# A change to a kernel

A Trainium2 kernel in raw Bass. Each change is traced through the code before it is run; then its result is given, and at the end why.

## The inputs

From the reference program:

~~~python
kernel_name = 'mk_adj_preln_d2_adj_r2_0a3ae3'
_drawn_inputs = setup_inputs
def setup_inputs(seed: int=0):
    np.random.seed(seed)
    _w = jnp.asarray
    def _rec_inputs():
        import jax
        import jax.numpy as jnp
        _gk = jax.random.key(seed)
        x = -9.806e-05 + 1 * jax.random.normal(jax.random.fold_in(_gk, 1), (4096, 64), jnp.float32)
        _a = jax.random.bernoulli(jax.random.fold_in(_gk, 2), 0.000976562, (4096, 4096))
        _a = jnp.logical_or(_a, jnp.swapaxes(_a, -1, -2))
        _a = jnp.logical_or(_a, jnp.eye(4096, dtype=bool))
        adj = _a.astype(jnp.int32)
        return (x, adj)
    x, adj = _rec_inputs()
    def _L0_gnn_setup():
        import jax, jax.numpy as jnp
        import numpy as np
        ALPHA = 0.2
        NEG_BIG = -9000000000000000.0
        key = jax.random.key(seed)
        k1, k2, k3, k4, k5 = jax.random.split(key, 5)
        N, M, F_in, F_out = (4096, 4096, 64, 64)
        item_embs = jax.random.normal(k1, (N, F_in), dtype=jnp.float32)
        entity_embs = jax.random.normal(k2, (M, F_in), dtype=jnp.float32)
        adj = jax.random.randint(k3, (N, M), 0, 2, dtype=jnp.int32)
        W = jax.random.normal(k4, (F_in, F_out), dtype=jnp.float32)
        a = jax.random.normal(k5, (2 * F_out, 1), dtype=jnp.float32)
        return {'item_embs': item_embs, 'entity_embs': entity_embs, 'adj': adj, 'W': W, 'a': a}
    _L0_gnn_all = _L0_gnn_setup()
    _L0_gnn_in = {k: v for k, v in _L0_gnn_all.items() if k in ('entity_embs', 'W', 'a')}
    del _L0_gnn_all
    def _L1_gnn_setup():
        import jax, jax.numpy as jnp
        import numpy as np
        N = 8192
        D = 64
        key = jax.random.key(seed)
        kx, ka = jax.random.split(key)
        x = jax.random.normal(kx, (N, D), dtype=jnp.float32)
        adj = jax.random.randint(ka, (N, N), 0, 2, dtype=jnp.int32)
        return {'x': x, 'adj': adj}
    _L1_gnn_all = _L1_gnn_setup()
    _L1_gnn_in = {k: v for k, v in _L1_gnn_all.items() if k in ()}
    del _L1_gnn_all
    return {'x': x, 'adj': adj, 'L0_gnn_entity_embs': _L0_gnn_in['entity_embs'], 'L0_gnn_W': _L0_gnn_in['W'], 'L0_gnn_a': _L0_gnn_in['a']}
def setup_inputs(seed=0):
    import zlib
    import numpy as np
    out = dict(_drawn_inputs(seed))
    spreads = {}
    factors = {}
    for name, (base, spread) in spreads.items():
        noise = np.random.default_rng([zlib.crc32(name.encode()), seed]).standard_normal(out[name].shape)
        drawn = base * np.exp(spread * noise) if base else spread * noise
        out[name] = jnp.asarray(drawn.astype(out[name].dtype))
    for name, factor in factors.items():
        out[name] = (out[name] * factor).astype(out[name].dtype)
    return out
~~~

## The kernel

This version passes the check below. Parts that the changes do not touch are left out, as marked.

~~~python
from contextlib import ExitStack
import concourse.bass as bass
from concourse import mybir
P = 128
F32 = mybir.dt.float32
BF16 = mybir.dt.bfloat16
# ... lines 7 to 12 stand in the diff
ALPHA = 0.2
EPS = 1e-5
HALF = 512
# ... lines 16 to 22 stand in the diff
SHIFT = 13
# ... lines 24 to 44 stand in the diff
    NP = NH // 2
    NT = M // P
    IT = N // P
    NQ = NT // 4
    first = [sum(HALVES[:b]) for b in range(NB + 1)]
    chunk0 = [f * NQ for f in first]
    NC = chunk0[NB]
    NC_STEPS = [NT * m // 2 for m in HALVES]
    start_of = [sum(NC_STEPS[:b]) for b in range(NB + 1)]
    STEPS_ALL = start_of[NB]
    def width(b):
        return HALVES[b] * HALF
# ... lines 57 to 59 left out
    def single(b):
        return HALVES[b] == 1
    def pair(b):
# ... lines 63 to 72 stand in the diff
        return max(b for b in range(NB) if chunk0[b] <= q)
    def step_of(p):
        b = block_of(p)
# ... lines 76 to 84 stand in the diff
    def read_at(b):
        return sum_at(b, NQ - 1) + 1
# ... lines 87 to 99 left out
    with ctx:
        def sb(name, shape, dt):
            return ctx.enter_context(nc.sbuf_tensor(name, shape, dt))
        def ps(name, shape, dt=F32):
# ... lines 104 to 115 stand in the diff
        enta = sb("enta", [P, NT, D + 1], F32)
        h3 = sb("h3", [P, IT, 3 * D], BF16)
        gtab = sb("gtab", [P, NT, KC], BF16)
        num = sb("num", [P, HALF], F32)
        ta = sb("ta", [P, HALF], F32)
        tm = sb("tm", [P, HALF], F32)
        rs = sb("rs", [P, HALF], F32)
        rows = sb("rows", [P, HALF], F32)
        mats = sb("mats", [P, 5, P], F32)
        eyeb = sb("eyeb", [P, P], BF16)
        onesf = sb("onesf", [P, P], F32)
# ... lines 127 to 147 stand in the diff
        mhalf = sb("mhalf", [P, 2 * SUB], F32)
        rstd0 = sb("rstd0", [P, NP, 2 * SUB], F32)
# ... lines 150 to 156 stand in the diff
        pick = mats[:, 3]
        both = mats[:, 4, 0:D]
        four = mats[:, 4, D:D + 32]
        mean2 = mean.rearrange("p (s d) -> p s d", s=2)[:, :, 0]
        inv = rows[D:P]
# ... lines 162 to 196 stand in the diff
        rowp = pa[:, 3]
        def acc2(b):
            return pb[:, (2, 1)[b % 2]]
        dens = pb[:, 0]
# ... lines 201 to 203 left out
        def bank_s(i):
            return (rowp, turned)[i]
# ... lines 206 to 209 left out
        esums = pb[:, 3, 0:4 * (D + 1)]
        def bank_c(p):
            return pa[:, 1] if p == 0 else pb[:, 3]
        ld_w = sem("ld_w")
# ... lines 214 to 221 stand in the diff
        dve_chain = sem("dve_chain")
        pool_chain = sem("pool_chain")
        arep_ready = sem("arep_ready")
        wrow_ps = sem("wrow_ps")
        wrow_sb = sem("wrow_sb")
        w1_sb = sem("w1_sb")
        w8_ready = sem("w8_ready")
# ... lines 229 to 233 left out
        tb_ready = sem("tb_ready")
# ... lines 235 to 248 left out
        s8_ready = sem("s8_ready")
# ... lines 250 to 252 left out
        um_ready = sem("um_ready")
        vb_ready = sem("vb_ready")
# ... lines 255 to 261 stand in the diff
        den_sb = sem("den_sb")
# ... lines 263 to 268 left out
        a_ready = sem("a_ready")
# ... lines 270 to 284 left out
        own_ready = sem("own_ready")
        piece_done = sem("piece_done")
        part_ready = sem("part_ready")
# ... lines 288 to 293 left out
        OWN = [v for v, (p, j) in enumerate(ORDER) if j // 2 == p]
        def own_at(v):
            return PIECE_AT[v] - 3
# ... lines 297 to 303 stand in the diff
            sp.dma_start(xs[:], xt).then_inc(ld_x, 16)
            for p in range(NP):
                sp.wait_ge(out_ready, p + 1)
                sp.dma_start(out[p], yp[:, p, 0:HALF]).then_inc(out_done, 16)
            sp.wait_ge(out_done, 16 * NP)
        @block.gpsimd
        def _(pool):
            g = nc.gpsimd
            steps = [0]
            def link(ins):
                steps[0] += 1
# ... lines 315 to 349 stand in the diff
            def deviations_first(p):
# ... lines 351 to 361 stand in the diff
            pool.wait_ge(esum_sb, 1)
            def third(k, dst):
                return g.tensor_tensor(dst, esp[:, 0], eyef[:, k:k + 1].to_broadcast([P, D + 1]), ALU.mult)
# ... lines 365 to 376 left out
            g.tensor_tensor(esp[:, 1], esp[:, 1], esum[:, 1], ALU.add).then_inc(esp_ready, 1)
            def deviations(b):
                pool.wait_ge(var_sb, b + 1)
                link(g.tensor_scalar(rstd[:], rstd[:], 1.0, EPS, ALU.mult, ALU.add))
                g.tensor_tensor(rstd[:], rstd[:], mhalf[:], ALU.pow).then_inc(rstd_ready, 1)
# ... lines 382 to 402 stand in the diff
                    if w < PIECES and n == own_at(w):
                        own(w)
            for w in OWN[4:6]:
                own(w)
            deviations(NP - 1)
            for w in OWN[6:]:
                own(w)
        @block.scalar
# ... lines 411 to 431 stand in the diff
            def sums_out(b):
                act.wait_ge(pv_done, start_of[b + 1])
                if single(b):
                    if b == 0:
                        act.wait_ge(esp_ready, 1)
                    sc.copy((tm, rs)[b][:], dens).then_inc(den_sb, 2)
                    sc.copy((ta, num)[b][:], acc2(b)).then_inc(num_sb, 2)
# ... lines 439 to 441 left out
                act.wait_ge(a_ready, p)
# ... lines 443 to 465 left out
            def normed_again(b):
# ... lines 467 to 469 left out
                for c in range(SUB):
                    for s in range(2):
                        k = c * 2 + s
                        e = sc.activation(hh[:, s * SUB + c], turned[:, k * D:(k + 1) * D], ACT.Copy,
                                          scale=rstd[:, k:k + 1])
                e.then_inc(hh_ready, 1)
            def highs(b):
                hh, at = natural(b)
                act.wait_ge(hh_ready, b + 1)
                sc.copy(h3[:, at, 0:D], hh).then_inc(hi_ready, 1)
            def middles(b):
                hh, at = natural(b)
                act.wait_ge(rest_ready, b + 1)
# ... lines 483 to 489 stand in the diff
                sc.activation(h0[:, p], bank_n(p), ACT.Relu).then_inc(x0_relu, 1)
# ... lines 491 to 507 left out
            sc.copy(ta[:, 0:4 * (D + 1)], esums).then_inc(esum_sb, 1)
# ... lines 509 to 523 stand in the diff
                if b >= 1 and jt == 1:
# ... lines 525 to 556 left out
        def _(dve):
            v = nc.vector
            steps = [0]
            def link(ins):
                steps[0] += 1
                ins.then_inc(dve_chain, 1)
                dve.wait_ge(dve_chain, steps[0])
            def normed(p):
                dve.wait_ge(rstd0_ps, p + 1)
                dve.wait_ge(x0_relu, p + 1)
                v.tensor_tensor(h0[:, p], h0[:, p], bank_n(p), ALU.mult).then_inc(h0_ready, 1)
            dve.wait_ge(ld_w, 32)
# ... lines 569 to 580 stand in the diff
            dve.wait_ge(lim_ps, 1)
            link(v.tensor_copy(lim[:, 0:2], turned[:, 3 * P:3 * P + 2]))
            link(v.tensor_tensor(lim[:, 2:3], lim[:, 0:1], lim[:, 1:2], ALU.add))
# ... lines 584 to 589 left out
            link(v.tensor_tensor(kq[:, 3], kq[:, 0], kq[:, 2], ALU.subtract))
            link(v.tensor_scalar(kq[:, 1], kq[:, 3], 0.5, float(STEPS), ALU.add, ALU.mult))
            link(v.tensor_scalar(kq[:, 0], kq[:, 1], ROUND, None, ALU.add))
# ... lines 593 to 608 stand in the diff
                sums = pa[:, k:k + HALVES[b]].rearrange("p k i -> p (k i)").bitcast(I32)
                dve.wait_ge(g_done, (b + 1) * NQ)
                if b >= 1:
                    dve.wait_ge(gt_ps, first[b])
                link(v.tensor_scalar(gmax[:, 0:W], sums, wk[:], None, ALU.min))
                v.scalar_tensor_tensor(out=gmax[:, 0:W], in0=sums, scalar=2.0 ** -23 / SHIFT, in1=gmax[:, 0:W],
                                       op0=ALU.mult, op1=ALU.add).then_inc(gmax_ready, 1)
            def largest(b, h):
                i = h - first[b]
                dve.wait_ge(gt_ps, h + 1)
                v.tensor_reduce(um[:, i * SUB:(i + 1) * SUB], bank_t(i).rearrange("p (c k) -> p c k", k=P),
                                X, ALU.max).then_inc(um_ready, 1)
            def shifts(b):
# ... lines 622 to 655 stand in the diff
                else:
                    dve.wait_ge(den_sb, 2 * (b + 2))
                    link(v.tensor_tensor(inv, inv, rs[D:P], ALU.add))
# ... lines 659 to 674 left out
            def normed_again(b):
# ... lines 676 to 679 left out
                v.tensor_tensor(hh.rearrange("p (s c) d -> p c s d", s=m),
                                turned.rearrange("p (c s d) -> p c s d", c=SUB, d=D)[:, :, s:s + m],
                                rstd[:].rearrange("p (c s) -> p c s", s=2)[:, :, s:s + m].unsqueeze(3).to_broadcast(
                                    [P, SUB, m, D]), ALU.mult).then_inc(hh_ready, 1)
            def rests(b):
                hh, at = natural(b)
                dve.wait_ge(hi_ready, b + 1)
                v.tensor_tensor(hh, hh, h3[:, at, 0:D], ALU.subtract).then_inc(rest_ready, 1)
            def lasts(b):
                hh, at = natural(b)
                dve.wait_ge(mid_ready, b + 1)
                v.tensor_tensor(h3[:, at, 2 * D:3 * D], hh, h3[:, at, D:2 * D], ALU.subtract).then_inc(h_ready, 1)
            def add_part(k):
# ... lines 693 to 706 stand in the diff
                W = width(b)
# ... lines 708 to 727 stand in the diff
                        inverses(b - 2)
# ... lines 729 to 742 left out
                if b + 1 < NB:
# ... lines 744 to 748 left out
                    if jt == SHIFTS[b]:
# ... lines 750 to 756 stand in the diff
            normed_again(NP - 1)
            rests(NP - 1)
            lasts(NP - 1)
            for p in range(NP):
                dve.wait_ge(piece_done, 26 + 2 * p)
                v.scalar_tensor_tensor(out=yp[:, p, 0:HALF], in0=gather(24 + 2 * p), scalar=-1.0, in1=xs[:, p],
                                       op0=ALU.add, op1=ALU.add).then_inc(out_ready, 1)
        @block.tensor
        def _(pe):
# ... lines 766 to 772 stand in the diff
                    pe.wait_ge(var0_sb, p)
                if p >= 2:
                    pe.wait_ge(vx_ready, 1)
                for c in range(SUB):
                    at = (p * SUB + c) * 2
                    mm = t.matmul(rowp[:, at:at + 2], sq0[:, p, c * P:(c + 1) * P], mean2, start=True, stop=True)
                mm.then_inc(var0_ps, 1)
            def deviation(p):
                pe.wait_ge(sd_ready, p + 1)
                pe.wait_ge(x0_relu, p + 1)
                for c in range(SUB):
                    for s in range(2):
                        k = s * SUB + c
                        mm = t.matmul(bank_n(p)[s * D:(s + 1) * D, c * P:(c + 1) * P],
# ... lines 787 to 789 left out
            def s_rows(p):
# ... lines 791 to 801 left out
                for i in range(2):
                    s = i * D
                    t.matmul(bank_s(i), w8[s:s + D], h0[s:s + D, p], start=True, stop=True).then_inc(srow_ps, 1)
            def s_cols(p):
                pe.wait_ge(h0_ready, 1 if p == 0 else NP)
                for c in range(SUB):
                    at = (p * SUB + c) * 2
                    mm = t.matmul(bank_c(p)[:, at:at + 2], h0[:, p, c * P:(c + 1) * P], w8s[:], start=True, stop=True)
                mm.then_inc(s8c_ps, 1)
# ... lines 811 to 817 stand in the diff
                    pe.wait_ge(gmax_ready, b)
# ... lines 819 to 827 stand in the diff
                i = h - first[b]
                pe.wait_ge(gmax_ready, b + 1)
                pe.wait_ge(s8_ready, 2 * (pair(b) + 1))
                if b >= 1:
                    pe.wait_ge(um_ready, first[b])
                for c in range(SUB):
                    mm = t.transpose(bank_t(i)[:, c * P:(c + 1) * P],
                                     gmax[:, i * HALF + c * P:i * HALF + (c + 1) * P], eyef)
                mm.then_inc(gt_ps, 1)
            def v_rows(b, h):
                i = h - first[b]
                pe.wait_ge(vb_ready, b + 1)
                pe.wait_ge(eyeb_ready, 1)
                pe.wait_ge(um_ready, first[b + 1])
                if b == 1:
                    pe.wait_ge(vx_ready, 1)
# ... lines 844 to 850 stand in the diff
                pe.wait_ge(esp_ready, 1)
                pe.wait_ge(lone_ready, b + 1)
                r = lone[:, cols(b)].rearrange("p (s i) -> p s i", i=HALF)
# ... lines 854 to 859 left out
            def combined():
                pe.wait_ge(den_sb, 4)
                pe.wait_ge(vx_ready, first[3])
                for s in range(2):
                    at = D + 32 * s
                    mm = t.matmul(turned[at:at + 32], four, (tm, rs)[s][:], start=True, stop=True, tile_position=(0, at))
# ... lines 866 to 879 left out
            def centred(b):
                pe.wait_ge(c_ready, b + 1)
                t.matmul(turned, centre, xs[:, b], start=True, stop=True).then_inc(xc_ps, 1)
            def variance_again(b):
                pe.wait_ge(sq_ready, b + 1)
                pe.wait_ge(relu_ready, b + 1)
                for c in range(SUB):
                    mm = t.matmul(rowp[:, 2 * c:2 * c + 2], tm[:, c * P:(c + 1) * P], mean2, start=True, stop=True)
                mm.then_inc(var_ps, 1)
                for c in range(SUB):
                    mm = t.transpose(turned[:, c * P:(c + 1) * P], ta[:, c * P:(c + 1) * P], eyef)
                mm.then_inc(hn_ps, 1)
            def neighbours(v, i):
# ... lines 893 to 906 stand in the diff
                        pe.wait_ge(part_ready, VISITS.index(v - 1) + 1)
# ... lines 908 to 911 left out
                for k in range(3):
                    for s in range(2):
                        mm = t.matmul(gather(v)[s * D:(s + 1) * D, :], h3[:, jt, k * D:(k + 1) * D],
# ... lines 915 to 918 left out
                if i == SUB - 1:
                    mm.then_inc(piece_done, 1)
            def column_sums(places):
                for k in places:
                    mm = t.matmul(esums, onesf[:], enta[:, 4 * k:4 * k + 4].rearrange("p t d -> p (t d)"),
                                  start=(k == 0), stop=(k == NT // 4 - 1))
                if NT // 4 - 1 in places:
                    mm.then_inc(esum_ps, 1)
            def centred_first(p):
                if p == 3:
                    pe.wait_ge(esum_sb, 1)
                t.matmul(bank_n(p), centre, xs[:, p], start=True, stop=True).then_inc(x0_ps, 1)
            pe.wait_ge(ld_eye, 16)
            pe.wait_ge(wrow_sb, 1)
            pe.wait_ge(w1_sb, 1)
            pe.wait_ge(m2_ready, 1)
            t.transpose(turned[0:2, 2 * P:3 * P], m2[:, 0:2], eyef).then_inc(m2t_ps, 1)
            pe.wait_ge(d2_ready, 1)
            pe.wait_ge(consts, 5)
            t.matmul(turned[:, 3 * P:3 * P + 2], onesf[0:2, :], d2[:], start=True, stop=True).then_inc(lim_ps, 1)
# ... lines 939 to 967 left out
            for n in range(STEPS_ALL):
# ... lines 969 to 992 left out
                if jt == 0 and b >= 2:
# ... lines 994 to 1000 stand in the diff
                for p, f in NORM.items():
# ... lines 1002 to 1033 left out
def kernel(x, adj, L0_gnn_entity_embs, L0_gnn_W, L0_gnn_a):
# ... lines 1035 to 1037 left out
    N, D = x.shape
    M = adj.shape[1]
# ... lines 1040 to 1049 stand in the diff
    wt = np.asarray(L0_gnn_W).T
    side = np.arange(P) // D
    same = (side[:, None] == side[None, :]).astype(np.float32)
# ... lines 1053 to 1075 left out
~~~

## The check

Each version is built for the chip and then run in the instruction-level simulator with its race detector on. The run must end, and the outputs must be finite and agree with the reference within bounds. A version can fail by a data race, a semaphore race, a deadlock, NaN or inf, wrong values, a read of memory that it has not written, or a refusal by the build. The simulator fills memory that was never written with NaN and refuses most reads of bytes that still belong to an earlier tile.

## Change 1, to the kernel above

~~~diff
--- before.py
+++ after.py
@@ -7,6 +7,8 @@
 FP8 = mybir.dt.float8e4
 I32 = mybir.dt.int32
 U16 = mybir.dt.uint16
+U8 = mybir.dt.uint8
+I8 = mybir.dt.int8
 ALU = mybir.AluOpType
 ACT = mybir.ActivationFunctionType
 X = mybir.AxisListType.X
@@ -16,7 +18,8 @@
 SUB = HALF // P
 HALVES = (1, 1, 2, 2, 2)
 CHUNK = 2048
-RING = 24
+UNIT = 2 * CHUNK
+SLOTS = 28
 YS = 5
 KC = 32
 STEPS = 18
@@ -24,21 +27,21 @@
 BASE = 6
 ROUND = 1.5 * 2.0 ** 23
 FLOOR = 16.0
-COLUMNS = ((0, 1, 2, 3, 4, 5, 6, 7), (0, 1, 2, 3, 4, 5, 6, 7), (2, 3, 4, 5, 6, 7, 0, 1), (4, 5, 6, 7, 0, 1, 2, 3), (6, 7, 0, 1, 2, 3, 4, 5))
+EDGE = 56
+CODE = 256 - EDGE - 48
+SPAN = 46.0
+NONE = 128.0
+STEP = 8.0
 ORDER = ((1, 0), (1, 1), (0, 0), (0, 1), (2, 0), (2, 1), (2, 2), (2, 3), (3, 0), (3, 1), (3, 2), (3, 3),
          (0, 2), (0, 3), (3, 4), (3, 5), (1, 2), (1, 3),
          (0, 4), (0, 5), (1, 4), (1, 5), (2, 4), (2, 5),
          (0, 6), (0, 7), (1, 6), (1, 7), (2, 6), (2, 7), (3, 6), (3, 7))
 PIECE_AT = (49, 53, 59, 63, 70, 74, 79, 83, 88, 92, 96, 100, 104, 108, 112, 116, 120, 124)
 PIECES = len(PIECE_AT)
-DIRECT = (0, 1, 4, 5, 6, 7, 8, 9, 10, 11, 14, 15)
-LOADED = tuple(v for v in range(len(ORDER)) if v not in DIRECT)
 VISITS = (1, 3, 7)
 OPENS = (0, 2, 4, 8, 12, 16, 22)
-PART_AT = (91, 95, 123)
-EDGES = 2
-RINGED = 4
-LOAD_AT = (28, 34, 64, 68)
+PART_AT = (75, 91, 123)
+UNDER_WAY = 11
 def graph_layers(nc, adj_t, xt, ent, w_t, a_cols, eye, out, N, M, D):
     NB = len(HALVES)
     NH = N // HALF
@@ -63,10 +66,6 @@
         return first[b] // 2
     def cols(b):
         return slice(first[b] % 2 * HALF, first[b] % 2 * HALF + width(b))
-    def tile_at(b, jt):
-        return COLUMNS[b][jt // SUB] * SUB + jt % SUB
-    def place(b, j):
-        return COLUMNS[b].index(j)
     def tiles(b):
         return 4 // HALVES[b]
     def block_of(q):
@@ -76,9 +75,29 @@
         return start_of[b] + (p - chunk0[b]) * 2
     def step_past(p):
         return step_of(p) + 2
+    def unit_at(b, u):
+        return chunk0[b] // 2 + u
+    def steps_of(U):
+        b = block_of(2 * U)
+        return start_of[b] + (2 * U - chunk0[b]) * 2
+    def chunks_of(p, j):
+        if p == 0:
+            return chunk0[0] + j, chunk0[1] + j
+        return chunk0[p + 1] + 2 * j, chunk0[p + 1] + 2 * j + 1
+    NU = NC // 2
+    def last_piece(U):
+        return max(v for v, (p, j) in enumerate(ORDER) if 2 * U in chunks_of(p, j) or 2 * U + 1 in chunks_of(p, j))
+    def free_at(U):
+        v = last_piece(U)
+        return max(steps_of(U), PIECE_AT[v] + SUB if v < PIECES else STEPS_ALL)
+    free_first = sorted(range(SLOTS), key=free_at)
+    slot_of = list(range(SLOTS)) + free_first[:NU - SLOTS]
+    def chunk_at(q):
+        return slot_of[q // 2], q % 2 * CHUNK
+    def landed_of(q):
+        return slot_of[q // 2] * 2 + q % 2, 16 * (1 + (q // 2 >= SLOTS))
     def landed_at(q):
-        n = min(24, max(0, int(q * 1.27 - 14.2))) if q < 32 else 0
-        return max(n, step_past(q - RING) + 5) if q >= RING else n
+        return min(24, max(0, int(q * 1.27 - 14.2))) if q < 32 else 2 * (q - 24) + 7
     def sum_at(b, k):
         n = landed_at(chunk0[b] + (k + 1) * HALVES[b] - 1) + (b >= 3)
         return max(n, read_at(b - 1) + 2) if b >= 2 else n
@@ -104,12 +123,11 @@
             return ctx.enter_context(nc.psum_tensor(name, shape, dt))
         def sem(name):
             return ctx.enter_context(nc.semaphore(name))
-        am = sb("am", [P, RING, CHUNK], BF16)
-        edge = sb("edge", [P, EDGES, 2 * CHUNK], FP8)
-        part = sb("part", [P, len(VISITS), HALF], F32)
+        am = sb("am", [P, SLOTS, UNIT], FP8)
+        coded = sb("coded", [P, 2, UNIT], U8)
         yp = sb("yp", [P, YS, 2 * HALF], F32)
         s8b = sb("s8b", [P, 2, 2 * HALF], F32)
-        vx = sb("vx", [P, 2, 2 * HALF], BF16)
+        vx = sb("vx", [P, 2, 2 * HALF], U8)
         gmax = sb("gmax", [P, 2 * HALF], F32)
         xs = sb("xs", [P, NP, HALF], F32)
         h0 = sb("h0", [P, NP, HALF], F32)
@@ -127,21 +145,19 @@
         w8 = sb("w8", [P, P], F32)
         w8s = sb("w8s", [P, 2], F32)
         w1c = sb("w1c", [P, 1], F32)
-        krow = sb("krow", [P, KC], F32)
         wk = sb("wk", [P, 1], F32)
-        unit = sb("unit", [P, 2 * SUB], BF16)
-        wt_sb = sb("wt_sb", [D, 2 * D], F32)
+        half = sb("half", [P, 1], F32)
+        wn = sb("wn", [P, 1], F32)
         a_sb = sb("a_sb", [D, 2], F32)
-        wrow = sb("wrow", [P, D], F32)
         tcol = sb("tcol", [P, NT], F32)
         t8neg = sb("t8neg", [P, NT], F32)
         tbias = sb("tbias", [P, NT], F32)
-        kq = sb("kq", [P, 4, NT], F32)
         pw = sb("pw", [P, NT], I32)
         m2 = sb("m2", [P, 3], F32)
         r2 = sb("r2", [2, 1], F32)
         d2 = sb("d2", [2, 2], F32)
-        lim = sb("lim", [P, 10], F32)
+        lim = sb("lim", [P, 12], F32)
+        delta = sb("delta", [P, 2], F32)
         s8c = sb("s8c", [P, IT], F32)
         esum = sb("esum", [P, 2, D + 1], F32)
         esp = sb("esp", [P, 2, D + 1], BF16)
@@ -150,7 +166,7 @@
         rstd = sb("rstd", [P, 2 * SUB], F32)
         um = sb("um", [P, 2 * SUB], F32)
         vq = sb("vq", [P, 4, 2 * SUB], F32)
-        vb = sb("vb", [P, 3, 2 * SUB], BF16)
+        vb = sb("vb", [P, 2 * SUB], BF16)
         eyef = mats[:, 0]
         centre = mats[:, 1]
         mean = mats[:, 2]
@@ -162,35 +178,31 @@
         lone = rows[0:3].bitcast(BF16)
         turn32 = gmax[D:P, 0:HALF]
         cols32 = turn32.rearrange("p (c k) -> p c k", k=32)[:, :, 0:1]
-        prod = am[:, 18:22].rearrange("p c n -> p (c n)").bitcast(F32)[:, 0:NT * D].rearrange(
-            "p (t d) -> p t d", d=D)
-        arep = am[0:D, 22].bitcast(F32)[:, 0:P]
+        prod = am[:, SLOTS - 2:SLOTS].rearrange("p c n -> p (c n)").bitcast(F32).rearrange("p (t d) -> p t d", d=D)
+        wt_sb = num[0:D, 0:2 * D]
+        arep = num[0:D, 2 * D:2 * D + P]
+        kq = num[:, 256:256 + 4 * NT].rearrange("p (k t) -> p k t", t=NT)
+        wrow = num[:, 384:384 + D]
+        krow = num[:, 448:448 + KC]
+        am_flat = am[:].rearrange("p u n -> p (u n)")
         sq0 = h3[:].rearrange("p t d -> p (t d)").bitcast(F32)[:, 0:NP * HALF].rearrange("p (q i) -> p q i", i=HALF)
-        def chunks_of(p, j):
+        def masks(v, i, s):
+            p, j = ORDER[v]
             if p == 0:
-                return chunk0[0] + place(0, j), chunk0[1] + place(1, j)
-            q = chunk0[p + 1] + 2 * place(p + 1, j)
-            return q, q + 1
-        def ring_chunk(u):
-            return NC - RING + u - RINGED
-        def edges(v):
-            u = LOADED.index(v)
-            if u < RINGED:
-                flat = edge[:, u % EDGES]
+                slot, at = chunk_at(chunk0[s] + j)
+                at += i * HALF
             else:
-                flat = am[:, ring_chunk(u) % RING].bitcast(FP8)
-            if ORDER[v][0] == 0:
-                return flat.rearrange("p (s t i) -> p t s i", s=2, t=SUB)
-            return flat.rearrange("p (t s i) -> p t s i", s=2, t=SUB)
-        def edges_flat(v):
-            u = LOADED.index(v)
-            flat = edge[:, u % EDGES] if u < RINGED else am[:, ring_chunk(u) % RING].bitcast(FP8)
-            return flat.rearrange("p (c n) -> p c n", c=2)
-        def masks(v, i, s):
-            if v in DIRECT:
-                at = i % 2 * 2 * HALF + s * HALF
-                return am[:, chunks_of(*ORDER[v])[i // 2] % RING, at:at + HALF]
-            return edges(v)[:, i, s]
+                slot, at = chunk_at(chunks_of(p, j)[i // 2])
+                at += i % 2 * 2 * HALF + s * HALF
+            return am[:, slot, at:at + HALF]
+        def diagonal(v):
+            p, j = ORDER[v]
+            slot, at = chunk_at(chunk0[j % 2] + j) if p == 0 else chunk_at(chunks_of(p, j)[0])
+            step = HALF + P if p == 0 else 2 * HALF + P
+            at += slot * UNIT + (j % 2 * HALF if p else 0)
+            return am_flat[:, at:at + SUB * step].rearrange("p (i k) -> p i k", k=step)[:, :, 0:P]
+        def part(k):
+            return h0[:, (0, 1, 0)[k]]
         pa = ps("pa", [P, 4, HALF])
         pb = ps("pb", [P, 4, HALF])
         turned = pa[:, 2]
@@ -214,8 +226,7 @@
         ld_eye = sem("ld_eye")
         ld_ent = sem("ld_ent")
         ld_x = sem("ld_x")
-        landed = [sem(f"landed{k}") for k in range(RING)]
-        edges_in = {v: sem(f"edges_in{v}") for v in LOADED}
+        landed = [sem(f"landed{k}") for k in range(2 * SLOTS)]
         out_done = sem("out_done")
         consts = sem("consts")
         eyeb_ready = sem("eyeb_ready")
@@ -255,7 +266,11 @@
         vrow_ps = sem("vrow_ps")
         vx_ready = sem("vx_ready")
         lone_ready = sem("lone_ready")
-        am_ready = sem("am_ready")
+        coded_ready = sem("coded_ready")
+        wn_ps = sem("wn_ps")
+        wn_sb = sem("wn_sb")
+        wn_ready = sem("wn_ready")
+        part_added = sem("part_added")
         y_made = sem("y_made")
         exp_done = sem("exp_done")
         pv_done = sem("pv_done")
@@ -297,7 +312,7 @@
         block = ctx.enter_context(nc.Block())
         @block.sync
         def _(sp):
-            sp.dma_start(wt_sb[:], w_t).then_inc(ld_w, 16)
+            sp.dma_start(wt_sb, w_t).then_inc(ld_w, 16)
             sp.dma_start(a_sb[:], a_cols).then_inc(ld_w, 16)
             sp.dma_start(enta[:], ent).then_inc(ld_ent, 16)
             sp.dma_start(mats[:], eye).then_inc(ld_eye, 16)
@@ -315,35 +330,34 @@
                 ins.then_inc(pool_chain, 1)
                 pool.wait_ge(pool_chain, steps[0])
             def load(q):
-                if q == 18:
+                if q // 2 == SLOTS - 2:
                     pool.wait_ge(m2_ready, 1)
-                if q == 22:
-                    pool.wait_ge(wrow_ps, 1)
-                if q >= RING:
-                    pool.wait_ge(y_made, step_past(q - RING))
-                pool.dma_start(am[:, q % RING], adj_t[q]).then_inc(landed[q % RING], 16)
-            def load_edges(u):
-                v = LOADED[u]
-                if u >= RINGED:
-                    pool.wait_ge(y_made, step_past(ring_chunk(u)))
-                elif u >= EDGES:
-                    pool.wait_ge(piece_done, LOADED[u - EDGES] + 1)
-                q, r = chunks_of(*ORDER[v])
-                pool.dma_start(edges_flat(v), adj_t[q:r + 1:r - q].rearrange("c p n -> p c n")).then_inc(edges_in[v], 16)
-            g.iota(krow[:], [[1, KC]], base=0, channel_multiplier=0,
+                if q >= UNDER_WAY:
+                    k, n = landed_of(q - UNDER_WAY)
+                    pool.wait_ge(landed[k], n)
+                if q // 2 >= SLOTS:
+                    U = slot_of[q // 2]
+                    pool.wait_ge(coded_ready, U + 1)
+                    pool.wait_ge(piece_done, last_piece(U) + 1)
+                slot, at = chunk_at(q)
+                pool.dma_start(am[:, slot, at:at + CHUNK], adj_t[q]).then_inc(landed[landed_of(q)[0]], 16)
+            g.iota(krow, [[1, KC]], base=0, channel_multiplier=0,
                    allow_small_or_imprecise_dtypes=True).then_inc(consts, 1)
             for k in range(P // KC):
                 link(g.iota(wk[k * KC:(k + 1) * KC], [[0, 1]], base=1, channel_multiplier=1,
                             allow_small_or_imprecise_dtypes=True))
             g.tensor_scalar(wk[:], wk[:], float(STEPS), 0.0, ALU.mult, ALU.add).then_inc(consts, 1)
             g.memset(onesf[:], 1.0).then_inc(consts, 1)
-            g.memset(unit[:], 1.0).then_inc(consts, 1)
+            g.memset(half[:], 0.5).then_inc(consts, 1)
             g.memset(mhalf[:], -0.5).then_inc(consts, 1)
             pool.wait_ge(consts, 5)
             for q in range(4):
                 load(q)
             pool.wait_ge(w1_sb, 1)
             g.tensor_tensor(w8[:], onesf[:], w1c[:].to_broadcast([P, P]), ALU.mult).then_inc(w8_ready, 1)
+            pool.wait_ge(wn_sb, 1)
+            link(g.tensor_tensor(wn[:], wn[:], half[:], ALU.pow))
+            g.tensor_scalar(wn[:], wn[:], 1.001 * D ** 0.5, 0.0, ALU.mult, ALU.add).then_inc(wn_ready, 1)
             pool.wait_ge(ld_eye, 16)
             link(g.tensor_tensor(w8s[:], w1c[:].to_broadcast([P, 2]), mean2, ALU.mult))
             g.tensor_scalar(w8s[:], w8s[:], float(D), 0.0, ALU.mult, ALU.add).then_inc(w8_ready, 1)
@@ -351,11 +365,11 @@
                 pool.wait_ge(var0_sb, p + 1)
                 link(g.tensor_scalar(rstd0[:, p], rstd0[:, p], 1.0, EPS, ALU.mult, ALU.add))
                 g.tensor_tensor(rstd0[:, p], rstd0[:, p], mhalf[:], ALU.pow).then_inc(sd_ready, 1)
-            for q in range(4, 18):
+            for q in range(4, UNDER_WAY):
                 load(q)
             deviations_first(0)
             deviations_first(1)
-            for q in range(18, RING):
+            for q in range(UNDER_WAY, 24):
                 load(q)
             deviations_first(2)
             deviations_first(3)
@@ -382,21 +396,20 @@
             def own(w):
                 p, j = ORDER[w]
                 pool.wait_ge(eyeb_ready, 1)
-                pool.wait_ge(edges_in[w], 16)
-                for i in range(SUB):
-                    e = edges(w)[:, i, j % 2, i * P:(i + 1) * P]
-                    g.tensor_tensor(e, e, eyeb[:], ALU.add, saturate=False).then_inc(own_ready, 1)
-            def edges_at(u):
-                return step_past(ring_chunk(u)) if u >= RINGED else LOAD_AT[u]
-            q, u = RING, 0
+                pool.wait_ge(coded_ready, chunks_of(p, j)[j % 2 if p == 0 else 0] // 2 + 1)
+                e = diagonal(w)
+                g.tensor_tensor(e, e, eyeb[:].unsqueeze(1).to_broadcast([P, SUB, P]), ALU.add,
+                                saturate=False).then_inc(own_ready, 1)
+            def load_step(q):
+                if q // 2 < SLOTS:
+                    return max(0, int((q - 24) * 1.4))
+                return free_at(slot_of[q // 2])
+            q = 24
             for n in range(STEPS_ALL):
                 b, jt = block_at(n)
-                while q < NC and step_past(q - RING) <= n:
+                while q < NC and load_step(q) <= n:
                     load(q)
                     q += 1
-                while u < len(LOADED) and edges_at(u) <= n:
-                    load_edges(u)
-                    u += 1
                 if b >= 2 and jt == FIN[b - 2]["vs"] + 1:
                     deviations(b - 2)
                 for w in OWN:
@@ -411,21 +424,26 @@
         def _(act):
             sc = nc.scalar
             act.wait_ge(wrow_ps, 1)
-            sc.copy(wrow[:], turned[:, 0:D]).then_inc(wrow_sb, 1)
+            sc.copy(wrow, turned[:, 0:D]).then_inc(wrow_sb, 1)
             sc.activation(w1c[:], turned[:, D:D + 1], ACT.Copy, scale=1 - ALPHA).then_inc(w1_sb, 1)
+            act.wait_ge(wn_ps, 1)
+            sc.copy(wn[:], turned[:, D:D + 1]).then_inc(wn_sb, 1)
             act.wait_ge(ld_eye, 16)
             sc.copy(eyeb[:], eyef).then_inc(eyeb_ready, 1)
             def s_rows(p):
+                if p == 0:
+                    act.wait_ge(tb_ready, 1)
                 if p >= 2:
                     act.wait_ge(y_made, start_of[p])
                 for i in range(2):
                     act.wait_ge(srow_ps, 2 * p + i + 1)
-                    sc.copy(s8b[:, p % 2, i * HALF:(i + 1) * HALF], bank_s(i)).then_inc(s8_ready, 1)
+                    sc.activation(s8b[:, p % 2, i * HALF:(i + 1) * HALF], bank_s(i), ACT.Copy,
+                                  scale=delta[:, 1:2]).then_inc(s8_ready, 1)
             def v_rows(b, h):
                 i = h - first[b]
                 act.wait_ge(vrow_ps, h + 1)
                 if b >= 3 and i == 0:
-                    act.wait_ge(am_ready, chunk0[b - 1])
+                    act.wait_ge(coded_ready, chunk0[b - 1] // 2)
                     act.wait_ge(lone_ready, b - 1)
                 at = h % 2 * HALF
                 sc.copy(vx[:, pair(b) % 2, at:at + HALF], bank_s(i)).then_inc(vx_ready, 1)
@@ -483,7 +501,10 @@
                 sc.copy(h3[:, at, D:2 * D], hh).then_inc(mid_ready, 1)
             def move_out(k):
                 act.wait_ge(piece_done, VISITS[k] + 1)
-                sc.copy(part[:, k], pb[:, 3]).then_inc(part_ready, 1)
+                act.wait_ge(a_ready, (1, 2, 2)[k])
+                if k == 2:
+                    act.wait_ge(part_added, 1)
+                sc.copy(part(k), pb[:, 3]).then_inc(part_ready, 1)
             def squares_first(p):
                 act.wait_ge(x0_ps, p + 1)
                 sc.activation(sq0[:, p], bank_n(p), ACT.Square).then_inc(x0_sq, 1)
@@ -509,15 +530,14 @@
             for p in range(2, NP):
                 squares_first(p)
                 variances_first(p)
-            act.wait_ge(tb_ready, 1)
             for n in range(STEPS_ALL):
                 b, jt = block_at(n)
                 act.wait_ge(y_made, n + 1)
                 m = 2 // HALVES[b]
                 for r in range(m):
                     y = yp[:, n % YS, r * HALF:r * HALF + width(b)]
-                    at = tile_at(b, jt * m + r)
-                    e = sc.activation(y, y, ACT.Exp, bias=tbias[:, at:at + 1])
+                    at = jt * m + r
+                    e = sc.activation(y, y, ACT.Exp, bias=tbias[:, at:at + 1], scale=delta[:, 0:1])
                 e.then_inc(exp_done, 1)
                 if n == COLS_AT[-1] + 1:
                     s_cols(range(1, NP))
@@ -569,12 +589,11 @@
             v.tensor_copy(arep, a_sb[:, 1:2].to_broadcast([D, P])).then_inc(arep_ready, 1)
             dve.wait_ge(wrow_sb, 1)
             dve.wait_ge(ld_ent, 16)
-            link(v.tensor_tensor(prod, enta[:, :, 0:D], wrow[:].unsqueeze(1).to_broadcast([P, NT, D]), ALU.mult))
+            link(v.tensor_tensor(prod, enta[:, :, 0:D], wrow.unsqueeze(1).to_broadcast([P, NT, D]), ALU.mult))
             link(v.tensor_reduce(tcol[:], prod, X, ALU.add))
             v.tensor_reduce(m2[:, 0:1], tcol[:], X, ALU.max)
             link(v.tensor_reduce(m2[:, 2:3], tcol[:], X, ALU.min))
             v.tensor_scalar(m2[:, 1:2], m2[:, 2:3], -1.0, None, ALU.mult).then_inc(m2_ready, 1)
-            v.tensor_scalar(t8neg[:], tcol[:], ALPHA - 1.0, None, ALU.mult)
             dve.wait_ge(m2t_ps, 1)
             link(v.tensor_reduce(r2[:], turned[0:2, 2 * P:3 * P], X, ALU.max))
             v.tensor_scalar(d2[:], eyef[0:2, 0:2], r2[:], None, ALU.mult).then_inc(d2_ready, 1)
@@ -593,16 +612,27 @@
             link(v.tensor_scalar(kq[:, 1], kq[:, 0], ROUND, None, ALU.subtract))
             v.tensor_scalar(pw[:], kq[:, 1], SHIFT * 2.0 ** 23, BASE * 2.0 ** 23, ALU.mult, ALU.add)
             dve.wait_ge(consts, 5)
-            link(v.tensor_tensor(gtab[:], krow[:].unsqueeze(1).to_broadcast([P, NT, KC]),
+            link(v.tensor_tensor(gtab[:], krow.unsqueeze(1).to_broadcast([P, NT, KC]),
                                  kq[:, 2].unsqueeze(2).to_broadcast([P, NT, KC]), ALU.is_equal))
             v.tensor_tensor(gtab[:], gtab[:], pw[:].bitcast(F32).unsqueeze(2).to_broadcast([P, NT, KC]),
                             ALU.mult).then_inc(gtab_ready, 1)
             link(v.tensor_scalar(lim[:, 5:6], lim[:, 2:3], 1.0 / ((KC - 1.0) * STEPS), None, ALU.mult))
             link(v.tensor_scalar(lim[:, 6:7], lim[:, 5:6], -1.5 * STEPS + 0.5 - BASE / SHIFT + 0.05, None, ALU.mult))
             link(v.tensor_tensor(lim[:, 7:8], lim[:, 6:7], lim[:, 1:2], ALU.subtract))
-            link(v.tensor_scalar(lim[:, 8:9], lim[:, 7:8], -ALPHA, 0.0, ALU.mult, ALU.max))
-            link(v.tensor_scalar(lim[:, 9:10], lim[:, 8:9], FLOOR, None, ALU.add))
-            v.tensor_scalar(tbias[:], tcol[:], lim[:, 9:10], None, ALU.add).then_inc(tb_ready, 1)
+            link(v.tensor_scalar(lim[:, 8:9], lim[:, 0:1], ALPHA, lim[:, 0:1], ALU.mult, ALU.max))
+            dve.wait_ge(wn_ready, 1)
+            link(v.tensor_tensor(lim[:, 9:10], lim[:, 8:9], wn[:], ALU.add))
+            link(v.tensor_scalar(lim[:, 10:11], lim[:, 7:8], -ALPHA, lim[:, 9:10], ALU.mult, ALU.add))
+            link(v.tensor_scalar(lim[:, 10:11], lim[:, 10:11], 1.0 / SPAN, STEP, ALU.mult, ALU.max))
+            link(v.tensor_scalar(delta[:, 0:1].bitcast(I32), lim[:, 10:11].bitcast(I32), 0x7F800000, None,
+                                 ALU.bitwise_and))
+            link(v.tensor_scalar(delta[:, 0:1], delta[:, 0:1], 2.0, None, ALU.mult))
+            link(v.reciprocal(delta[:, 1:2], delta[:, 0:1]))
+            link(v.tensor_scalar(lim[:, 10:11], delta[:, 0:1], 48.0, lim[:, 9:10], ALU.mult, ALU.subtract))
+            link(v.tensor_scalar(lim[:, 11:12], lim[:, 9:10], delta[:, 1:2], CODE - NONE, ALU.mult, ALU.add))
+            link(v.tensor_scalar(lim[:, 8:9], delta[:, 1:2], -1.0, None, ALU.mult))
+            v.tensor_scalar(t8neg[:], tcol[:], ALPHA - 1.0, delta[:, 1:2], ALU.mult, ALU.mult)
+            v.tensor_scalar(tbias[:], tcol[:], lim[:, 10:11], None, ALU.add).then_inc(tb_ready, 1)
             def read_sums(b):
                 W = width(b)
                 k = first[b] % 2
@@ -622,34 +652,31 @@
                 s = HALVES[b] * SUB
                 dve.wait_ge(um_ready, first[b + 1])
                 dve.wait_ge(s_col, 1 if pair(b) == 0 else 2)
-                v.tensor_scalar(vq[:, 3, 0:s], um[:, 0:s], STEPS / 2.0, -3e38, ALU.is_ge, ALU.mult)
                 link(v.tensor_scalar(vq[:, 0, 0:s], um[:, 0:s], lim[:, 5:6], lim[:, 7:8], ALU.mult, ALU.add))
                 link(v.tensor_tensor(vq[:, 1, 0:s], vq[:, 0, 0:s], s8c[:, first[b] * SUB:first[b + 1] * SUB], ALU.add))
                 link(v.scalar_tensor_tensor(out=vq[:, 2, 0:s], in0=vq[:, 0, 0:s], scalar=ALPHA, in1=vq[:, 1, 0:s],
                                             op0=ALU.mult, op1=ALU.max))
-                link(v.tensor_scalar(vb[:, 0, 0:s], vq[:, 2, 0:s], -1.0, lim[:, 9:10], ALU.mult, ALU.subtract))
-                link(v.scalar_tensor_tensor(out=vb[:, 1, 0:s], in0=vq[:, 3, 0:s], scalar=-8.0, in1=vb[:, 0, 0:s],
-                                            op0=ALU.add, op1=ALU.max))
+                link(v.tensor_scalar(vq[:, 1, 0:s], vq[:, 2, 0:s], lim[:, 8:9], lim[:, 11:12], ALU.mult, ALU.add))
+                link(v.scalar_tensor_tensor(out=vq[:, 0, 0:s], in0=um[:, 0:s], scalar=STEPS / 2.0, in1=vq[:, 1, 0:s],
+                                            op0=ALU.is_ge, op1=ALU.mult))
                 if b >= 1:
                     dve.wait_ge(vrow_ps, first[b])
-                v.tensor_tensor(vb[:, 2, 0:s].bitcast(U16), vb[:, 1, 0:s].bitcast(U16),
-                                unit[:, 0:s].bitcast(U16), ALU.bitwise_xor).then_inc(vb_ready, 1)
-            def put_shift(b, c):
-                q = chunk0[b] + c
-                if c == 0:
+                v.tensor_scalar(vb[:, 0:s], vq[:, 0, 0:s], NONE, None, ALU.add).then_inc(vb_ready, 1)
+            def put_codes(b, u):
+                U = unit_at(b, u)
+                if u == 0:
                     dve.wait_ge(vx_ready, first[b + 1])
-                for w in DIRECT:
-                    if q in chunks_of(*ORDER[w]):
-                        dve.wait_ge(piece_done, w + 1)
-                at = am[:, q % RING:q % RING + 2].bitcast(U16).rearrange("p c (t i) -> p (c t) i", t=tiles(b))
-                v.tensor_tensor(at, at, vx[:, pair(b) % 2, cols(b)].bitcast(U16).unsqueeze(1).to_broadcast(
-                    [P, 2 * tiles(b), width(b)]), ALU.bitwise_xor).then_inc(am_ready, 2)
+                t = 2 * tiles(b)
+                v.tensor_tensor(coded[:, U % 2].bitcast(U16).rearrange("p (t i) -> p t i", t=t),
+                                am[:, slot_of[U]].bitcast(U16).rearrange("p (t i) -> p t i", t=t),
+                                vx[:, pair(b) % 2, cols(b)].bitcast(U16).unsqueeze(1).to_broadcast(
+                                    [P, t, width(b) // 2]), ALU.add).then_inc(coded_ready, 1)
             def lone_rows(b):
                 dve.wait_ge(vx_ready, first[b + 1])
                 if b >= 2:
                     dve.wait_ge(pv_done, start_of[b - 1] + LONE_AT + 2)
-                v.tensor_scalar(lone[:, cols(b)], vx[0:3, pair(b) % 2, cols(b)], -2.0 ** 126 * (1 - 2.0 ** -9), None,
-                                ALU.is_le).then_inc(lone_ready, 1)
+                v.tensor_scalar(lone[:, cols(b)], vx[0:3, pair(b) % 2, cols(b)], NONE, None,
+                                ALU.is_equal).then_inc(lone_ready, 1)
             def inverses(b):
                 if b == 0:
                     dve.wait_ge(inv_in, 1)
@@ -693,14 +720,14 @@
                 p = ORDER[VISITS[k]][0]
                 dve.wait_ge(part_ready, k + 1)
                 dve.wait_ge(xc_ps, unit_of(2 * p + 1))
-                return v.tensor_tensor(xs[:, p], xs[:, p], part[:, k], ALU.add)
+                v.tensor_tensor(xs[:, p], xs[:, p], part(k), ALU.add).then_inc(part_added, 1)
             normed(0)
             normed(1)
             dve.wait_ge(eyeb_ready, 1)
             read_sums(0)
             largest(0, 0)
             shifts(0)
-            put_shift(0, 0)
+            put_codes(0, 0)
             lone_rows(0)
             for n in range(STEPS_ALL):
                 b, jt = block_at(n)
@@ -708,20 +735,20 @@
                 c = jt // 2
                 if jt == 0:
                     dve.wait_ge(s8_ready, 2 * (pair(b) + 1))
-                if jt % 2 == 0:
-                    dve.wait_ge(am_ready, chunk0[b] + c + 1)
+                if jt % SUB == 0:
+                    dve.wait_ge(coded_ready, unit_at(b, c // 2) + 1)
                 if n >= YS:
                     dve.wait_ge(pv_done, n - YS + 1)
                 m = 2 // HALVES[b]
                 for r in range(m):
-                    at = tile_at(b, jt * m + r)
-                    e = jt % 2 * 2 * HALF + r * HALF
+                    at = jt * m + r
+                    e = jt % SUB * 2 * HALF + r * HALF
                     y = v.scalar_tensor_tensor(out=yp[:, n % YS, r * HALF:r * HALF + W], in0=s8b[:, pair(b) % 2, cols(b)],
-                                               scalar=t8neg[:, at:at + 1], in1=am[:, (chunk0[b] + c) % RING, e:e + W],
+                                               scalar=t8neg[:, at:at + 1], in1=coded[:, unit_at(b, c // 2) % 2, e:e + W].bitcast(I8),
                                                op0=ALU.max, op1=ALU.add)
                 y.then_inc(y_made, 1)
                 if jt % SUB == SUB - 1 and c + 1 < HALVES[b] * NQ:
-                    put_shift(b, c + 1)
+                    put_codes(b, c // 2 + 1)
                 if b >= 2:
                     f = FIN[b - 2]
                     if jt == f["inv"]:
@@ -750,7 +777,7 @@
                         shifts(b + 1)
                     if n + 1 == start_of[b + 1]:
                         lone_rows(b + 1)
-                        put_shift(b + 1, 0)
+                        put_codes(b + 1, 0)
             inverses(NP - 1)
             weighted(NP - 1)
             rows_on(NP - 1)
@@ -766,7 +793,9 @@
             t = nc.tensor
             pe.wait_ge(arep_ready, 1)
             t.matmul(turned[:, 0:D], arep, wt_sb[:, 0:D], start=True, stop=True)
-            t.matmul(turned[:, D:D + 1], wt_sb[:], a_sb[:, 0:1], start=True, stop=True).then_inc(wrow_ps, 1)
+            t.matmul(turned[:, D:D + 1], wt_sb, a_sb[:, 0:1], start=True, stop=True).then_inc(wrow_ps, 1)
+            pe.wait_ge(w8_ready, 1)
+            t.matmul(turned[:, D:D + 1], w8[0:D], w1c[0:D], start=True, stop=True).then_inc(wn_ps, 1)
             def variance(p):
                 pe.wait_ge(x0_sq, p + 1)
                 if p >= 1:
@@ -811,7 +840,7 @@
             def biggest(b, k):
                 m, T, W = HALVES[b], tiles(b), width(b)
                 for q in range(chunk0[b] + k * m, chunk0[b] + (k + 1) * m):
-                    pe.wait_ge(landed[q % RING], 16 * (q // RING + 1))
+                    pe.wait_ge(landed[landed_of(q)[0]], landed_of(q)[1])
                 if b == 1 and k == 0:
                     pe.wait_ge(s_col, 1)
                 if b >= 2 and k == 0:
@@ -819,9 +848,10 @@
                 for i in range(m):
                     for g in range(4):
                         jt = 4 * k + g
-                        at = jt % T * W + i * HALF
-                        mm = t.matmul(pa[g * KC:(g + 1) * KC, first[b] % 2 + i], gtab[:, tile_at(b, jt)],
-                                      am[:, (chunk0[b] + jt // T) % RING, at:at + HALF],
+                        slot, at = chunk_at(chunk0[b] + jt // T)
+                        at += jt % T * W + i * HALF
+                        mm = t.matmul(pa[g * KC:(g + 1) * KC, first[b] % 2 + i], gtab[:, jt],
+                                      am[:, slot, at:at + HALF],
                                       start=(k == 0), stop=(k == NQ - 1), tile_position=(0, g * KC))
                 mm.then_inc(g_done, 1)
             def turn(b, h):
@@ -844,7 +874,7 @@
                     pe.wait_ge(var0_sb, NP)
                 for c in range(SUB):
                     k = i * SUB + c
-                    mm = t.matmul(bank_s(i)[:, c * P:(c + 1) * P], vb[:, 2, k:k + 1].to_broadcast([P, P]), eyeb[:],
+                    mm = t.matmul(bank_s(i)[:, c * P:(c + 1) * P], vb[:, k:k + 1].to_broadcast([P, P]), eyeb[:],
                                   start=True, stop=True)
                 mm.then_inc(vrow_ps, 1)
             def lone_rows(b):
@@ -893,14 +923,11 @@
                 p, j = ORDER[v]
                 jt = j * SUB + i
                 if i == 0:
-                    if v in DIRECT:
-                        for q in chunks_of(p, j):
-                            pe.wait_ge(landed[q % RING], 16 * (q // RING + 1))
-                    else:
-                        pe.wait_ge(edges_in[v], 16)
+                    for q in chunks_of(p, j):
+                        pe.wait_ge(landed[landed_of(q)[0]], landed_of(q)[1])
                     pe.wait_ge(h_ready, unit_of(j))
                     if v in OWN:
-                        pe.wait_ge(own_ready, (OWN.index(v) + 1) * SUB)
+                        pe.wait_ge(own_ready, OWN.index(v) + 1)
                     if v == 0:
                         pe.wait_ge(s_col, 2)
                     elif v - 1 in VISITS:
@@ -994,7 +1021,7 @@
                     pe.wait_ge(num_sb, 2 * (b - 1))
                 final = n + 1 == start_of[b + 1]
                 for s in range(2):
-                    at = tile_at(b, 2 * jt + s if single(b) else jt)
+                    at = 2 * jt + s if single(b) else jt
                     t.matmul(acc2(b)[s * D:(s + 1) * D, :], enta[:, at, 0:D],
                              yp[:, n % YS, s * HALF:(s + 1) * HALF],
                              start=(jt == 0), stop=final, tile_position=(0, s * D))
@@ -1040,10 +1067,9 @@
     NT, NP = M // P, N // HALF // 2
     parts = []
     r = 0
-    for m, order in zip(HALVES, COLUMNS):
+    for m in HALVES:
         t = 4 // m
-        a = np.asarray(adj)[r:r + m * HALF].reshape(m * HALF, M // HALF, HALF)[:, list(order)]
-        a = a.reshape(m * HALF, NT // t, t, P).transpose(1, 3, 2, 0)
+        a = np.asarray(adj)[r:r + m * HALF].reshape(m * HALF, NT // t, t, P).transpose(1, 3, 2, 0)
         parts.append(a.reshape(NT // t, P, CHUNK))
         r += m * HALF
     e = np.ascontiguousarray(np.asarray(L0_gnn_entity_embs).reshape(NT, P, D).transpose(1, 0, 2))
~~~

### Trace

1. The diff, in order.
- Constants: U8/I8, UNIT 4096, SLOTS 28, coding constants, PART_AT and UNDER_WAY; COLUMNS, DIRECT and edge loads are dropped.
- Helpers: units, `slot_of`, `landed_of`, new `landed_at`.
- SBUF: `am` fp8, `coded`, `vx` U8, `wn`, `half`, `delta`, `lim` widened; `wt_sb`, `arep`, `kq`, `wrow`, `krow` move into `num`, `prod` into the last two slots, `part` into `h0`.
- Semaphores: `landed` x56, `coded_ready`, `wn_ps`, `wn_sb`, `wn_ready`, `part_added`.
- Pool: load throttle, reuse waits, `wn`, one strided `own` add.
- ACT: `wn` copy from `turned`, scaled `s8b`, Exp scale.
- DVE: delta chain, shifts, `put_codes`, int8 y input, `add_part`.
- PE: one extra matmul into `turned[:, D:D+1]`, new masks and landed waits.
- Host: natural column order.

2. Space. Large tensors: am 114688, coded 8192, yp 20480, s8b 8192, vx 2048, gmax 4096, xs 8192, h0 8192, enta 8320, h3 12288, gtab 2048, five 2048-byte tensors 10240, mats/eyeb/onesf 3328: 210304. The small ones sum to 2412, giving 212716. The Trainium skill (SBUF page) puts usable space at about 208 KiB, 212992. It fits by 276 bytes unpadded; allocator padding is not shown.

3. Slots. chunk0 = 0, 8, 16, 32, 48, 64; NU = 32. Units 28 to 31 reuse slots. Free steps: unit 8, piece 0, 49+4 = 53; unit 9, 57; units 0 and 4, piece 3, 67. So `slot_of[28:]` = 8, 9, 0, 4. Load of q=56 waits `coded_ready` 9 and `piece_done` 1; q=60 waits `coded_ready` 1 and `piece_done` 4. Chunks 0 and 1 are used only by (0,0) and (0,1), pieces 2 and 3. Reuse is ordered.

4. Does a reuse wait block Pool from work needed earlier? `own(2)` is issued at 56 and `own(3)` at 60, before the load at 67. Chunk 57 is asked for at 53 and scheduled as landed at 73; chunk 63 at 67 against 85. The throttle waits for q-11, always earlier in the queue. No cycle appears in these lines. Round two values: slot 8 waits 32, matching two DMAs per chunk place.

5. `own` addresses. p=1, j=3: slot 11, offset 512, step 1152; the last run ends at 512+3456+128 = 4096. p=0, j=1: chunk 9, slot 4, offset 2048, step 640, ends 2048+1920+128 = 4096. They match `masks`. The wait is for the unit already coded: chunk 9 gives 5. The final piece waits 32. Coding therefore reads the mask before it is changed.

6. Coding. fp8 1.0 is 56. vb = 128+24+(lim9-v)/delta, at most about 198; plus 56 is 254, with no carry into the other byte. A U16 add stays below 2^24 and is exact. As int8 an edge is -48+(lim9-v)/delta, and `tbias` adds 48*delta-lim9, leaving score-v. A non-edge is 56*delta lower against a span of 46*delta. Integers 128 to 255 are exact in bf16. A lone row has exactly 128. Delta is at least 16, so rounding moves an exponent by at most 8. Values hold.

7. `coded` alternates by U%2. `put_codes` for U follows the y reads of U-2 on DVE, and each new unit is waited for at jt%4 == 0. `vx` reuse: b=3 waits 8 units, b=4 waits 16. Both cover the former readers.

8. Overlays in `num`: `wt_sb` 0:128, `arep` 128:256, `kq` 256:384, `wrow` 384:448, `krow` 448:480 are disjoint. `prod` is 8192 bytes, slots 26 and 27; q=52 waits `m2_ready`. Apart from `wrow` at startup, ACT first writes num in `sums_out(1)`, after the tb chain.

9. Could startup lock? PE waits `w8_ready` 1, which Pool gives after `w1_sb`; then `wn_ps`, ACT copy, `wn_sb`, Pool, `wn_ready`, DVE. None of these waits leads back.

10. `add_part` now increments `part_added` and no longer returns its instruction. Its callers are left out, so use of the return cannot be settled. Part 2 waits `part_added` 1, protecting part 0.

11. The new PSUM use: PE issues `t.matmul(turned[:, D:D+1], w8[0:D], w1c[0:D]...)` and ACT `sc.copy(wn[:], turned[:, D:D+1]).then_inc(wn_sb, 1)`. The first overwrite is safe: `w8_ready` follows `w1_sb`, and ACT read `wrow` before that. What orders the copy against PE's next write to this bank?

12. PE next waits `ld_eye`, `wrow_sb`, `w1_sb`, `m2_ready`, then runs `t.transpose(turned[0:2, 2 * P:3 * P], ...)`. `m2_ready` comes from DVE after `wrow_sb` and `ld_ent`; it does not involve `wn_sb`. The copy's only completion increment goes to Pool and reaches DVE at `wn_ready`, after `lim`. PE in-order issue covers only `wn_ps`, the start of the copy. So ACT may still be reading bank pa[:,2], partitions 0 to 127, while PE writes it in partitions 0 and 1.

13. Do different columns save it? Columns 64 and 256:384 are different bytes but one 2 KiB bank and quadrant. The Trainium skill (PSUM page) says two engines on the same bank and quadrant collide even at disjoint columns. Elsewhere this code orders exactly such pairs: `variance` writes separate columns of `rowp` yet waits `var0_sb`. The `lim` matmul adds `d2_ready` and `consts` 5, neither after `wn_sb`, so it is unordered too. In typical timing the entity load and two 2048-element DVE ops delay `m2_ready`, so actual overlap is unlikely.

14. The slot, coding and loop changes close. The open fault is the ACT read of `turned` for `wn` against PE's m2 transpose, a bank pair that no semaphore orders. A detector working from ordering should report it early; one working from actual overlap might not. Smaller doubts are tight SBUF and the hidden callers of `add_part`. The forecast is a data race on the PSUM bank.

Verdict before the run: it fails with a data race (chance of passing: 45 in 100).

### Result

The version was refused by the build.

~~~text
AssertionError: ran out of SBUF while allocating tensor rstd (dt.float32[128, 8]); need 32B, have 0B (base=229344, top=229344)
  line 1098, in kernel: graph_layers(nc, out=out, N=N, M=M, D=D, **ins)
  line 166, in graph_layers: rstd = sb("rstd", [P, 2 * SUB], F32)
  line 121, in sb: return ctx.enter_context(nc.sbuf_tensor(name, shape, dt))
~~~

## Trying a fix

The build stops in `sb("rstd", ...)`: 32B asked, 0B left at 229344. Step 2 added the sizes unpadded and trusted a rounded limit. With each tensor rounded up to 32 bytes, those from `am` to `rstd0` total 212832, so the start is likely 16512. `rstd` 32, `um` 32, `vq` 128 and `vb` 32 still need 224. The change grows the total mainly by `am` at 28 slots of 4096 and by `coded`. A repair must free 224 bytes without cutting slots. `pw` fits the unused columns 480:512 of `num`. `tcol` fits columns 0:32, whose `wt_sb` reads end before `wrow_sb`; both are needed only during startup as far as the printed lines show, so 256 bytes come free. The unordered `wn` copy against the `m2` transpose, found in step 12, would remain behind the refusal; a PE wait on `wn_sb` orders it.

~~~diff
--- before.py
+++ after.py
@@ -150,8 +150,6 @@
         wn = sb("wn", [P, 1], F32)
         a_sb = sb("a_sb", [D, 2], F32)
-        tcol = sb("tcol", [P, NT], F32)
         t8neg = sb("t8neg", [P, NT], F32)
         tbias = sb("tbias", [P, NT], F32)
-        pw = sb("pw", [P, NT], I32)
         m2 = sb("m2", [P, 3], F32)
         r2 = sb("r2", [2, 1], F32)
@@ -185,4 +183,6 @@
         wrow = num[:, 384:384 + D]
         krow = num[:, 448:448 + KC]
+        tcol = num[:, 0:NT]
+        pw = num[:, 480:480 + NT].bitcast(I32)
         am_flat = am[:].rearrange("p u n -> p (u n)")
         sq0 = h3[:].rearrange("p t d -> p (t d)").bitcast(F32)[:, 0:NP * HALF].rearrange("p (q i) -> p q i", i=HALF)
@@ -959,4 +959,5 @@
             pe.wait_ge(wrow_sb, 1)
             pe.wait_ge(w1_sb, 1)
+            pe.wait_ge(wn_sb, 1)
             pe.wait_ge(m2_ready, 1)
             t.transpose(turned[0:2, 2 * P:3 * P], m2[:, 0:2], eyef).then_inc(m2t_ps, 1)
~~~

Freeing 256 bytes against 224 leaves 32, so allocation should finish. `tcol` is written after `wrow_sb`, hence after both matmuls read `wt_sb`, and `num` is next written by `sums_out(1)`, long after `tb_ready`. The `wn_sb` wait leads back only to the earlier matmul, so it cannot lock. Remaining risks are a hidden late use of `tcol`, the hidden callers of `add_part`, and any fault in the coding or slot reuse that the refusal hid. Chance of passing: 72 in 100.

The patched version passed the check.

The pass confirms that moving `tcol` and `pw` gives enough room; the patched version was not run on a chip. It cures the refusal and cuts no slot. The PE wait on `wn_sb` was not tested alone, and it holds the m2 transpose back until the `wn` copy ends. "`num` is next written by `sums_out(1)`" is false: DVE first writes `kq` and `pw` there, in other columns. "The change grows the total mainly by `am` at 28 slots of 4096 and by `coded`" is wrong about `coded`: it takes 8192 bytes per partition, as the dropped `edge` did. Of the large tensors `am` alone grows, by 16384 bytes, and the dropped, narrowed and moved tensors give part of that back. That no left-out line uses `tcol` or `pw` later was a guess.

## Why change 1 failed

Every SBUF tensor holds its bytes on each partition for the whole kernel, and the Trainium skill's SBUF page puts the usable space at only about 208 KiB. Before the change the SBUF tensors together took 6760 unpadded bytes less per partition, so there was room for both rounding and whatever lies below the first tensor. The change spent that room.

On a chip. The build refuses this version, so no program exists and nothing reaches a chip.

On a chip. The build refuses this version, so no program exists and nothing reaches a chip.

The trace in hindsight. Step 2 went wrong. Its sum is right: 210304 + 2412 = 212716. It then closed with "It fits by 276 bytes unpadded; allocator padding is not shown", which treats an approximate limit as exact and padding as nothing.

The printed shapes gave the warning. `w8s`, `w1c`, `wk`, `half`, `wn`, `a_sb`, `m2`, `r2`, `d2`, `lim`, `delta`, `esum`, `esp` and `vb` are not multiples of 32 bytes. Rounding them costs 340 bytes in all, more than the 276 that step 2 counted, and brings the total to 213056, above the page's about 208 KiB. The last step reduced this to "tight SBUF" and ranked it below a race, although a refusal by the build comes before any run.

Steps 11 to 13 named a second fault: the `wn` copy from `turned` against the m2 transpose. The patched version adds `pe.wait_ge(wn_sb, 1)`, which orders the pair. No run had the space without that wait, so whether the detector would have reported the race is not known.

Step 6 also holds a false inference: "Delta is at least 16, so rounding moves an exponent by at most 8". Rounding the code to an integer moves the exponent by up to delta / 2, and a lower bound on delta sets no upper bound on that; delta doubles with each power of two that `lim[:, 10:11]` reaches above 8. This has no part in the refusal.

To carry over. When a change enlarges SBUF tensors until an unpadded sum lies a few hundred bytes under the approximate limit, round every tensor up to a multiple of 32 bytes and add them again before calling it a fit. A refusal for space comes before any run, so settle that doubt before weighing a run-time race.
